# A change to a kernel

A Trainium2 kernel in raw Bass. Each change is traced through the code before it is run; then its result is given, and at the end why.

## The inputs

From the reference program:

~~~python
kernel_name = 'mk_sandwich_d2_jaxref_r8_917bb6'
~~~

The reference program's inputs, by name, type and shape:

~~~text
L0_attn_x: float32 [2, 1024, 256]
L0_attn_wq_codes: float32 [256, 2048]
L0_attn_wq_scales: float32 [8, 2048]
L0_attn_bq: float32 [2048]
L0_attn_wk_codes: float32 [256, 2048]
L0_attn_wk_scales: float32 [8, 2048]
L0_attn_bk: float32 [2048]
L0_attn_wv_codes: float32 [256, 2048]
L0_attn_wv_scales: float32 [8, 2048]
L0_attn_bv: float32 [2048]
L0_attn_wo_codes: float32 [2048, 256]
L0_attn_wo_scales: float32 [64, 256]
L0_attn_bo: float32 [256]
L0_ffn_gate_w: float32 [704, 256]
L0_ffn_up_w: float32 [704, 256]
L0_ffn_down_w: float32 [256, 704]
L0_ffn_gate_s: float32 [704]
L0_ffn_up_s: float32 [704]
L0_ffn_down_s: float32 [256]
L1_attn_w_attn: float32 [256, 768]
L1_attn_b_attn: float32 [768]
L1_attn_w_proj: float32 [256, 256]
L1_attn_b_proj: float32 [256]
L1_ffn_gate_w: float32 [16, 256]
L1_ffn_Wg: float32 [16, 256, 128]
L1_ffn_Wu: float32 [16, 256, 128]
L1_ffn_Wd: float32 [16, 128, 256]
L1_ffn_sWg: float32 [256, 256]
L1_ffn_sWu: float32 [256, 256]
L1_ffn_sWd: float32 [256, 256]
~~~

## The kernel

This version passes the check below. Parts that the changes do not touch are left out, as marked.

~~~python
import itertools
from contextlib import ExitStack
import concourse.bass as bass
from concourse import mybir
F32 = mybir.dt.float32
F32R = mybir.dt.float32r
F16 = mybir.dt.float16
BF16 = mybir.dt.bfloat16
ALU = mybir.AluOpType
ACT = mybir.ActivationFunctionType
AX = mybir.AxisListType
P = 128
BATCH, SEQ, C = 2, 1024, 256
TOK = BATCH * SEQ
TT = TOK // P
KC = C // P
NB = 512
GT = NB // P
# ... lines 19 to 23 left out
IM = 128
INTER0 = 704
N_FFN0 = -(-INTER0 // IM)
N_EXPERT, N_TOP, N_SHARED = 16, 8, 2
# ... lines 28 to 56 left out
def project(nc, out, stationary, moving):
    for kt in range(KC):
        ins = three_passes(nc, out, stationary(kt), moving(kt), start=kt == 0, stop=kt == KC - 1)
    return ins
# ... lines 61 to 92 left out
        self.nc, self.k, self.x, self.load, self.out, self.bank = nc, k, x, load or x is None, out, bank
# ... lines 94 to 98 left out
        small, at = {}, 0
# ... lines 100 to 107 left out
        self.own, self.pool_own = (st.sem(n) for n in ("own", "pool_own"))
# ... lines 109 to 182 left out
    def normalise(self, src, g, done, of=slice(0, GT)):
# ... lines 184 to 266 left out
    def turn(self, pe, g, banks, kts=range(KC)):
        pe.wait_ge(self.x_normed, g + 1)
        for n, kt in enumerate(kts):
# ... lines 270 to 273 left out
    def take_hi(self, act, g, banks, kts=range(KC)):
# ... lines 275 to 278 left out
    def take_lo(self, dve, g, banks, kts=range(KC)):
# ... lines 280 to 319 left out
HP = 2
# ... lines 321 to 324 left out
def attention0_stage(nc, k, name, ins, after, mlp):
    scale = float(D0) ** -0.5
# ... lines 327 to 356 left out
        half, i = divmod(slot, half_tiles)
# ... lines 358 to 361 left out
        half, i = divmod(slot, half_tiles)
# ... lines 363 to 384 left out
        for slot in slots_of(m):
# ... lines 386 to 395 left out
        at = ring_place(m, kind, unit) - 2
        if at < 0:
            return None
        earlier, number = in_ring[at]
        return earlier, number - (m if isinstance(m, int) else 1) * per_pass_of[earlier]
    with ExitStack() as ctx:
# ... lines 402 to 405 left out
        scales = [qk_scales_in[:, 0:nq], qk_scales_in[:, nq:], v_in[:, nq:], wo_in[:, nq:]]
# ... lines 407 to 442 left out
        hi_done, lo_done, lo_done_dve, weighed = (sem(n) for n in ("hi_done", "lo_done", "lo_done_dve", "weighed"))
# ... lines 444 to 477 left out
        last = lambda m: isinstance(m, int) and m == passes - 1
# ... lines 479 to 590 left out
        def _(pool):
# ... lines 592 to 618 left out
            def weights(m, at):
                if not last(m):
                    if at == SCALE_Q:
                        wait(pool, landed_qk, m, 3 * 16, 3 * 16)
                        nc.gpsimd.tensor_tensor(scales[0], scales[0], scale_row[:].broadcast_to([P, nq]),
                                                ALU.mult).then_inc(split, 1)
                    if at in MULTIPLY:
                        which = MULTIPLY[at]
                        if which == 0:
                            wait(pool, split, m, 1, 5)
                        elif which > 1:
                            wait(pool, (landed_v, landed_o)[which - 2], m, 16, 16)
                        nc.gpsimd.tensor_tensor(codes[which], codes[which], scales[which], ALU.mult).then_inc(multiplied, 1)
                    if at in QK_LO:
                        head = QK_LO[at]
                        wait(pool, w_hi_done, m, 3, 1 if head == 0 else 3)
                        wait(pool, qk_done, m, QK, 8 + 4 * (head + 1))
                        hi, lo = (by_row(h[:, 0:2, :, head_cols(head)]) for h in w)
                        nc.gpsimd.tensor_tensor(lo, by_row(qk_codes[:, :, :, head_cols(head)]), f32(hi), ALU.subtract)
                        nc.gpsimd.tensor_scalar(bias_qk[:, head:head + 1], bias_in[:, head:head + 1], scale, 1.0, ALU.mult, ALU.mult)
                        nc.gpsimd.tensor_scalar(bias_qk[:, HP + head:HP + head + 1], bias_in[:, HP + head:HP + head + 1],
                                                1.0, 1.0, ALU.mult, ALU.mult).then_inc(wqk_ready, 1)
                    if at == V_LO:
                        wait(pool, w_hi_done, m, 3, 2)
                        wait(pool, v_taken, m, V, V)
                        values = slice(2 * nq, 3 * nq)
                        nc.gpsimd.tensor_tensor(flat(w[1])[:, values], codes[2], f32(flat(w[0])[:, values]), ALU.subtract)
                        nc.gpsimd.tensor_scalar(bias_v[:], bias_v_in[:], 1.0, 1.0, ALU.mult, ALU.mult).then_inc(wv_ready, 1)
                if not first(m) and at in WO_LO:
                    head = WO_LO[at]
                    wait(pool, wo_hi_done, m, 2, head - 1)
                    nc.gpsimd.tensor_tensor(wo[1][:, head, :], wo_codes(head), f32(wo[0][:, head, :]),
                                            ALU.subtract).then_inc(wo_ready, 1)
# ... lines 652 to 656 left out
            def slot(m, at):
                part = at + 1 - WEIGH_AT
                if there(m, part, PARTS) and not by_dve(m, part):
                    wait(pool, hi_done, m, PARTS, part + 1)
                    split_lo(nc.gpsimd, part, lo_done)
                piece = v_split_at(m, at)
                if piece is not None and there(m, piece, V_PIECES):
                    v_lo(m, piece)
                if at < TILES:
                    weights(m, at)
                if last(m):
                    if at == 0:
                        after.prepare(pool)
                    if at in STATS_ACC:
                        after.early_gpsimd(pool, STATS_ACC[at])
                    if at in ADD_X:
                        after.scale_x(pool, ADD_X[at])
# ... lines 674 to 679 left out
        def _(pe):
# ... lines 681 to 696 left out
            def project_v(m, unit):
# ... lines 698 to 702 left out
                for j in range(2):
                    t = b * ST + 2 * n + j
                    mm = project(nc, bank[:, j * HP * D0:(j + 1) * HP * D0],
# ... lines 706 to 708 left out
            def score(m, tile):
# ... lines 710 to 715 left out
                for c in range(SEQ // NB):
                    mm = three_passes(nc, scores(tile)[:, c, :], [h[:, head, t * P:(t + 1) * P] for h in q],
                                      [h[:, head, c * NB:(c + 1) * NB] for h in key])
                mm.then_inc(score_full, 1)
            def weigh(m, part):
# ... lines 721 to 732 left out
                for kt in (2 * j, 2 * j + 1):
                    mm = three_passes(nc, o_bank(group), [h[:, kt, head_cols(head)] for h in v], probT_part(part, kt),
                                      start=kt == 0, stop=kt == ST - 1)
                mm.then_inc(weighed, 1)
            def output(m, unit):
# ... lines 738 to 745 left out
                for j in range(2):
                    t = part * 2 + j
                    mm = three_passes(nc, bank[:, j * C:(j + 1) * C], [h[:, t * P:(t + 1) * P] for h in o],
                                      [h[:, head, :] for h in wo])
                mm.then_inc(out_full, 1)
            def slot(m, at):
                if there(m, at + 1, TILES):
                    score(m, at + 1)
                if first(m) and at in TURN_AT:
                    g = TURN_AT[at]
                    if g > QG:
                        pe.wait_ge(norm.lo_done, g * KC)
                    norm.turn(pe, g, turn_banks(g)).then_inc(norm.turned, 1)
                for kind, unit in uses_of(m, at):
                    (project_qk if kind == "qk" else project_v if kind == "v" else output)(m, unit)
                if there(m, at - WEIGH_AT, PARTS):
                    weigh(m, at - WEIGH_AT)
                if last(m) and at in TURN_X:
                    g = TURN_X[at]
                    after.turn(pe, g, last_turn_banks(g)).then_inc(after.turned, 1)
            pe.wait_ge(consts, 3 * 16)
            for g in range(QG):
                norm.turn(pe, g, norm.banks(g)).then_inc(norm.turned, 1)
            pe.wait_ge(first_w, 1)
            for c in range(QG):
                pe.wait_ge(norm.lo_done, (c + 1) * KC)
# ... lines 772 to 777 left out
        def _(act):
# ... lines 779 to 791 left out
            def probT_take(m, part):
# ... lines 793 to 797 left out
                nc.scalar.activation(hi, f32(lo), ACT.Copy).then_inc(hi_done, 1)
            def keep_o(m, group):
                wait(act, weighed, m, PARTS, (group + 1) * GT)
                wait(act, out_full, m, OUTS, 2 * group)
                nc.scalar.activation(in_runs(o[0][:]), by_query(o_bank(group)), ACT.Copy).then_inc(o_hi_done, 1)
            def v_hi(m, piece):
# ... lines 804 to 807 left out
                nc.scalar.activation(v[0][:, to, cols], v_whole[:, to, cols], ACT.Copy).then_inc(v_hi_done, 1)
            def weights(m, at):
                if not last(m):
                    if at in QK_HI:
                        head = QK_HI[at]
                        wait(act, multiplied, m, 4, 2 if head == 0 else 3)
                        wait(act, qk_full, m, QK, 8 + 4 * (head + 1))
                        nc.scalar.activation(by_row(w[0][:, 0:2, :, head_cols(head)]), by_row(qk_codes[:, :, :, head_cols(head)]),
                                             ACT.Copy).then_inc(w_hi_done, 1)
                    if at == V_HI:
                        wait(act, multiplied, m, 4, 3)
                        wait(act, v_full, m, V, V)
                        nc.scalar.activation(flat(w[0])[:, 2 * nq:3 * nq], codes[2], ACT.Copy).then_inc(w_hi_done, 1)
                if not first(m) and at in WO_HI:
                    head = WO_HI[at]
                    wait(act, multiplied, m, 4, 0)
                    wait(act, out_full, m, OUTS, 0 if head else -4)
                    nc.scalar.activation(wo[0][:, head, :], wo_codes(head), ACT.Copy).then_inc(wo_hi_done, 1)
            def slot(m, at):
                part = at + 1 - WEIGH_AT
                if there(m, part, PARTS):
                    probT_take(m, part)
                if (at - KEEP_AT) % GT == 0 and there(m, (at - KEEP_AT) // GT, GROUPS):
                    keep_o(m, (at - KEEP_AT) // GT)
                if first(m) and at in TAKE_AT:
                    g = TAKE_AT[at]
                    act.wait_ge(norm.turned, g + 1)
                    norm.take_hi(act, g, turn_banks(g))
                unit = qk_unit(at)
                if unit is not None and there(m, unit, QK):
                    take_qk(m, unit)
                if there(m, at + 1, TILES):
                    exp(m, at + 1)
                if first(m) and at == 0:
                    norm.normalise_x(act, QG + 1)
                piece = v_split_at(m, at)
                if piece is not None and there(m, piece, V_PIECES):
                    v_hi(m, piece)
                if at < TILES:
                    weights(m, at)
                if last(m):
                    if at in NORM_ACC:
                        after.early_scalar(act, NORM_ACC[at])
                    if at in NORM_X:
                        after.normalise_x(act, NORM_X[at])
                    if at == FIRST_HI:
                        nc.scalar.activation(neg_max[:, 0:1], neg_max[:, 0:1], ACT.Silu)
                        mlp.first_hi(act, first_scaled, first_hi)
                    if at in TAKE_X:
                        g = TAKE_X[at]
                        act.wait_ge(after.turned, g + 1)
                        after.take_hi(act, g, last_turn_banks(g))
# ... lines 860 to 869 left out
        def _(dve):
# ... lines 871 to 922 left out
            def slot(m, at):
                if there(m, at, TILES):
                    turn_prob(m, at)
                if (at - 5) % GT == 0 and there(m, (at - 5) // GT, GROUPS):
                    invert(m, (at - 5) // GT)
                if there(m, at + 1, TILES):
                    row_max(m, at + 1)
                if (at - KEEP_AT) % GT == 0 and there(m, (at - KEEP_AT) // GT, GROUPS):
                    o_lo(m, (at - KEEP_AT) // GT)
                if first(m) and at in TAKE_AT:
                    norm.take_lo(dve, TAKE_AT[at], turn_banks(TAKE_AT[at]))
                if first(m) and at == OUT_AT[0]:
                    dve.wait_ge(acc_set, 16 * ST)
                if first(m) and at == OUT_AT[0] + half_tiles:
                    dve.wait_ge(acc_set, 16 * TT)
                for kind, unit in uses_of(m, at):
                    (take_qk_lo if kind == "qk" else take_v if kind == "v" else add_up)(m, unit)
                part = at + 1 - WEIGH_AT
                if there(m, part, PARTS) and by_dve(m, part):
                    dve.wait_ge(hi_done, (passes - 1) * PARTS + part + 1)
                    split_lo(nc.vector, part, lo_done_dve)
                if last(m):
                    if at in STATS_ACC:
                        g = STATS_ACC[at]
                        dve.wait_ge(added, (passes - 1) * OUTS + (6 if g == 0 else 8))
                        after.early_vector(dve, g)
                    if at in ADD_X:
                        after.add_up(dve, ADD_X[at])
                    if at == SCALE_MLP:
                        mlp.scale_first(dve, first_scaled)
                    if at in TAKE_X:
                        after.take_lo(dve, TAKE_X[at], last_turn_banks(TAKE_X[at]))
# ... lines 955 to 967 left out
def f32(ap):
    return ap.bitcast(F32)
class Mlp0:
# ... lines 971 to 973 left out
        self.cols_up, self.cols_down = KC * IM, 2 * KC * IM
# ... lines 975 to 977 left out
        self.scales = st.sb("scales", [P, 2, N_FFN0])
# ... lines 979 to 981 left out
    def load_first(self, sp):
        sp.dma_start(self.first_part, self.w_dram[0]).then_inc(self.landed[0], 16)
        sp.dma_start(self.first_row, self.out_scale.partition_broadcast(P)).then_inc(self.landed[0], 16)
        sp.dma_start(self.scales[:], self.scales_dram.rearrange("s p n -> p s n")).then_inc(self.landed[0], 16)
    def load_second(self, sp):
        sp.dma_start(self.second_part, self.w_dram[1]).then_inc(self.landed[1], 16)
    def scale_down(self, part, row):
        down_in = part[:, self.cols_down:self.cols]
        return self.nc.vector.tensor_tensor(down_in, down_in, row, ALU.mult)
# ... lines 991 to 995 left out
    def first_hi(self, act, scaled, done):
        act.wait_ge(scaled, 1)
        self.nc.scalar.activation(self.first_halves[0], self.first_part, ACT.Copy).then_inc(done, 1)
    def first_lo(self, pool, hi_done):
        pool.wait_ge(hi_done, 1)
        self.nc.gpsimd.tensor_tensor(self.first_halves[1], self.first_part, f32(self.first_halves[0]), ALU.subtract)
    def half_of(self, w, s, at):
        return [h[:, at] for h in self.first_halves] if s == 0 else [h[:, s % N_FFN0, at] for h in w]
    def block(self, before, after, early):
        nc, k = self.nc, self.k
        scales = self.scales
        cols_up, cols_down, cols = self.cols_up, self.cols_down, self.cols
        N = N_FFN0
# ... lines 1009 to 1014 stand in the diff
        COPY = {(c + 1) * N: c for c in range(TOK // NB - 1)}
        NEXT_ACC, NEXT_ACC_ACT, NEXT_ADD = {7: 0, 13: 1}, {8: 0, 14: 1}, {9: 0, 15: 1}
        NEXT_STATS, NEXT_X_ACT, NEXT_TURN = {10: 0, 15: 1}, {11: 0, 16: 1}, {12: 0, 17: 1}
        slots = [("step", 0)]
        for s in range(STEPS):
            slots += [("step", s + 1)] if s + 1 < STEPS else []
            slots += [("x", X_TURN[s])] if s in X_TURN else []
            slots += [("next", NEXT_TURN[s])] if s in NEXT_TURN else []
        slot_at = {what: n for n, what in enumerate(slots)}
        with ExitStack() as ctx:
# ... lines 1025 to 1027 left out
            gate_act, hidden = st.sb("gate_act", [P, 2, NB]), st.sb("hidden", [P, 2, NB])
            hid = st.halves("hid", [P, 2, NB])
            zeros = st.sb("zeros", [1, NB], F32R)
            zeros_set = st.sem("zeros_set")
            row_kept, scaled, w_hi_done, w_ready = (st.sem(n) for n in ("row_kept", "scaled", "w_hi_done", "w_ready"))
            gate_full, up_full, silu_done, prod_done = (
                st.sem(n) for n in ("gate_full", "up_full", "silu_done", "prod_done"))
            hi_done, lo_done, down_full, copied = (st.sem(n) for n in ("hi_done", "lo_done", "down_full", "copied"))
            block = ctx.enter_context(nc.Block())
            slot = lambda what: k.psum[:, 2 * (slot_at[what] % 2):2 * (slot_at[what] % 2) + 2, :]
            down_banks = lambda c: k.psum[:, 4 + 2 * (c % 2):6 + 2 * (c % 2), :]
            down_tile = lambda c, j: k.psum[:, 4 + 2 * (c % 2) + j // 2, j % 2 * C:(j % 2 + 1) * C]
            whole = lambda e: (self.first_part, self.second_part)[e] if e < 2 else staged[:, e - 1, :]
            def wait_slot(pe, what):
                n = slot_at[what]
                if n >= 2:
                    kind, of = slots[n - 2]
                    if kind == "step":
                        pe.wait_ge(prod_done, of + 1)
                    else:
                        pe.wait_ge((before if kind == "x" else after).lo_done, (of + 1) * KC)
            @block.sync
            def _(sp):
                for e in range(2, N):
# ... lines 1052 to 1055 left out
                sp.wait_ge(w_ready, N)
# ... lines 1057 to 1059 left out
            def _(pe):
                def turn(norm, kind, g):
                    wait_slot(pe, (kind, g))
                    norm.turn(pe, g, slot((kind, g))).then_inc(norm.turned, 1)
                def gate_up(s):
                    e, c = part_of(s), chunk_of(s)
                    tokens = slice(c * NB, (c + 1) * NB)
                    x = lambda kt: [h[:, kt, tokens] for h in k.xT]
                    wait_slot(pe, ("step", s))
                    early_halves = e == 0 and c == 0
                    if not early_halves:
                        pe.wait_ge(w_ready, splits_before[e] + 1)
# ... lines 1072 to 1081 stand in the diff
                    pe.wait_ge(hi_done, s + 1)
                    if e == 0 and c >= 2:
                        pe.wait_ge(copied, c - 1)
                    if e == 0 and c == 3:
                        early.leave_banks(pe)
                    if e == 0:
# ... lines 1088 to 1093 stand in the diff
                                             start=False, stop=False)
                    pe.wait_ge(lo_done, s + 1)
                    for j in range(GT):
                        mm = nc.tensor.matmul(down_tile(c, j), hid[1][:, s % 2, j * P:(j + 1) * P], weights[0],
                                              start=False, stop=e == N - 1 and j % 2 == 1)
                    mm.then_inc(down_full, 1)
                gate_up(0)
                for s in range(STEPS):
# ... lines 1102 to 1114 left out
            @block.scalar
            def _(act):
                def split_hi(e):
                    if e > 1:
                        act.wait_ge(scaled, e - 1)
                    nc.scalar.activation(w[0][:, e, :], whole(e), ACT.Copy).then_inc(w_hi_done, 1)
                def silu(s):
                    e = part_of(s)
# ... lines 1123 to 1135 stand in the diff
                                         down_banks(c).rearrange("p a b -> p (a b)"), ACT.Copy).then_inc(copied, 1)
                def take_hi(norm, kind, g):
                    act.wait_ge(norm.turned, g + 1)
                    norm.take_hi(act, g, slot((kind, g)))
                split_hi(SPLIT[-1])
                for s in range(STEPS):
                    silu(s)
                    split_hidden(s)
# ... lines 1144 to 1165 left out
            def _(pool):
                def split_lo(e):
                    pool.wait_ge(w_hi_done, splits_before[e] + 1)
                    nc.gpsimd.tensor_tensor(w[1][:, e, :], whole(e), f32(w[0][:, e, :]), ALU.subtract).then_inc(w_ready, 1)
                nc.gpsimd.memset(f32(zeros[:]), 0.0).then_inc(zeros_set, 1)
                split_lo(SPLIT[-1])
                before.scale_acc(pool, 2)
                after.prepare(pool)
# ... lines 1174 to 1180 stand in the diff
                    if s == 0:
                        before.scale_acc(pool, 3)
                    if s in X_STATS:
                        before.scale_x(pool, X_STATS[s])
                    if s in NEXT_ACC:
                        after.scale_acc(pool, NEXT_ACC[s])
                    if s in NEXT_STATS:
                        after.scale_x(pool, NEXT_STATS[s])
                    early.gpsimd(pool, s)
            @block.vector
            def _(dve):
                def scale_down(e):
# ... lines 1193 to 1202 stand in the diff
                before.stats_acc(dve, 2)
                nc.vector.tensor_copy(row[:], self.first_row).then_inc(row_kept, 1)
                dve.wait_ge(row_kept, 1)
                for s in range(STEPS):
                    product(s)
                    if s + 2 < N:
                        scale_down(s + 2)
                    if s == 0:
                        before.stats_acc(dve, 3)
                    if s - 1 in X_TURN:
                        before.take_lo(dve, X_TURN[s - 1], slot(("x", X_TURN[s - 1])))
                    early.vector(dve, s - 1, 0)
                    if s - 1 in NEXT_TURN:
                        after.take_lo(dve, NEXT_TURN[s - 1], slot(("next", NEXT_TURN[s - 1])))
# ... lines 1217 to 1230 left out
class Moe:
    FIRST_EXPERTS = 6
    STAGED = 5
    def __init__(self, nc, ctx, k, w_dram, router_dram, norm, final):
# ... lines 1235 to 1247 left out
        self.cols_up, self.cols_down = KC * IM, 2 * KC * IM
# ... lines 1249 to 1257 left out
        self.router_landed, self.own, self.r_ready = (st.sem(x) for x in ("router_landed", "own", "r_ready"))
        self.w_hi_done, self.w_ready = ([st.sem(f"{n}_{part}") for part in ("in", "down")] for n in ("w_hi_done", "w_ready"))
        self.gate_full, self.up_full, self.silu_done, self.prod_done = (
            st.sem(x) for x in ("gate_full", "up_full", "silu_done", "prod_done"))
        self.hi_done, self.lo_done, self.down_full, self.acc_done = (
            st.sem(x) for x in ("hi_done", "lo_done", "down_full", "acc_done"))
# ... lines 1264 to 1269 left out
        self.staged, self.w, self.gate_act, self.hidden, self.hid = staged, w, gate_act, hidden, hid
# ... lines 1271 to 1286 left out
    def gate_up(self, pe, p):
# ... lines 1288 to 1290 left out
        pe.wait_ge(self.norm.lo_done, (c + 1) * KC)
        if p >= 2:
            pe.wait_ge(self.prod_done, p - 1)
        x = lambda kt: [h[:, kt, self.tokens(c)] for h in k.xT]
        for bank, first, full in ((0, 0, self.gate_full), (1, self.cols_up, self.up_full)):
            weights = lambda kt: [self.half_of(half, v, slice(first + kt * IM, first + (kt + 1) * IM)) for half in range(2)]
            project(nc, k.psum[:, self.slots[p % 2][bank], :], weights, x).then_inc(full, 1)
    def down_tile(self, j):
        return self.k.psum[:, self.down_banks[j // 2], j % 2 * C:(j % 2 + 1) * C]
    def down(self, pe, p):
# ... lines 1301 to 1303 left out
        for j in range(GT):
            if j in waits:
                pe.wait_ge(self.lo_done, waits[j])
            if p and j % 2 == 0:
                pe.wait_ge(self.acc_done, 2 * p - 1 + j // 2)
            mm = three_passes(self.nc, self.down_tile(j), [h[p % 2][:, j * P:(j + 1) * P] for h in self.hid],
                              [self.half_of(half, v, slice(self.cols_down, self.cols)) for half in range(2)])
            if j % 2:
                mm.then_inc(self.down_full, 1)
    def logits(self, pe, c, bank):
        pe.wait_ge(self.norm.lo_done, (c + 1) * KC)
        if c:
            pe.wait_ge(self.wide_taken, c)
        mm = project(self.nc, self.k.psum[0:N_EXPERT, bank, :], lambda kt: [r[:, kt, :] for r in self.r],
                     lambda kt: [h[:, kt, self.tokens(c)] for h in self.k.xT])
        mm.then_inc(self.wide_full, 1)
# ... lines 1320 to 1324 left out
    def turn_logits(self, pe, b, bank):
        pe.wait_ge(self.wide_taken, (b + 1) * BATCH_GROUPS)
        for t in range(b * TT // BATCH, (b + 1) * TT // BATCH):
            c, j = t // GT, t % GT
            mm = self.nc.tensor.transpose(self.k.psum[:, bank, t * N_EXPERT:(t + 1) * N_EXPERT],
                                          self.wide[0:N_EXPERT, c % 2, j * P:(j + 1) * P], self.k.ident[0:N_EXPERT, 0:N_EXPERT])
        mm.then_inc(self.logits_full, 1)
    def turn(self, pe, g):
        self.norm.turn(pe, g, self.k.psum[:, self.aux[0]:self.aux[1] + 1, :]).then_inc(self.norm.turned, 1)
    def tensor(self, pe, p):
# ... lines 1335 to 1338 left out
        if p in self.TURN:
            if self.TURN[p] > BATCH_GROUPS:
                pe.wait_ge(self.norm.lo_done, self.TURN[p] * KC)
            self.turn(pe, self.TURN[p])
        if p in self.LOGITS:
            pe.wait_ge(self.norm.lo_done, TT // GT * KC)
# ... lines 1345 to 1350 left out
    def split_hi(self, act, v, part):
        cols = self.part_cols[part]
        act.wait_ge(self.landed[v % self.STAGED], 16 * (v // self.STAGED + 1))
        if v >= 2 and part == 0:
            act.wait_ge(self.up_full, self.last_step[v - 2] + 1)
        elif v >= 2:
            act.wait_ge(self.down_full, 2 * (self.last_step[v - 2] + 1))
        self.nc.scalar.activation(self.half_of(0, v, cols), self.staged[v % self.STAGED][:, cols],
                                  ACT.Copy).then_inc(self.w_hi_done[part], 1)
    def silu(self, act, p):
        act.wait_ge(self.gate_full, p + 1)
        if p >= 2:
            act.wait_ge(self.prod_done, p - 1)
        self.nc.scalar.activation(self.gate_act[p % 2], self.k.psum[:, self.slots[p % 2][0], :], ACT.Silu).then_inc(self.silu_done, 1)
    def hidden_hi(self, act, p):
        for count, at in self.parts_of(p):
            act.wait_ge(self.prod_done, count)
            if p >= 2:
                act.wait_ge(self.down_full, 2 * (p - 1))
            self.nc.scalar.activation(self.hid[0][p % 2][:, at], self.hidden[p % 2][:, at], ACT.Copy).then_inc(self.hi_done, 1)
    def minus_exp(self, act, b, bank):
        scores = self.logits_of(b, bank)
        act.wait_ge(self.logits_full, b + 1)
        self.nc.scalar.activation(scores, scores, ACT.Exp, scale=-1.0).then_inc(self.exp_ready, 1)
# ... lines 1375 to 1412 left out
    def hidden_lo(self, pool, p):
        if p >= len(self.steps):
            return
        for count, at in self.parts_of(p):
            pool.wait_ge(self.hi_done, count)
            self.nc.gpsimd.tensor_tensor(self.hid[1][p % 2][:, at], self.hidden[p % 2][:, at], f32(self.hid[0][p % 2][:, at]),
                                         ALU.subtract).then_inc(self.lo_done, 1)
# ... lines 1420 to 1435 left out
    def product(self, dve, p):
        dve.wait_ge(self.silu_done, p + 1)
        dve.wait_ge(self.up_full, p + 1)
        if p >= 2:
            dve.wait_ge(self.lo_done, p - 1)
        for count, at in self.parts_of(p):
            self.nc.vector.tensor_tensor(self.hidden[p % 2][:, at], self.k.psum[:, self.slots[p % 2][1], at], self.gate_act[p % 2][:, at],
                                         ALU.mult).then_inc(self.prod_done, 1)
    def add_up(self, dve, p):
        e, c, v = self.steps[p]
        for j in range(GT):
            if j % 2 == 0:
                dve.wait_ge(self.down_full, 2 * p + j // 2 + 1)
# ... lines 1449 to 1475 left out
        link.step(dve, nc.vector.scalar_tensor_tensor(out=rest, in0=rest, scalar=0.0, in1=self.score[:, tiles, :],
                                                      op0=ALU.is_lt, op1=ALU.mult))
# ... lines 1478 to 1506 left out
HG = 4
HEAD_ROWS = P // HG
# ... lines 1509 to 1512 left out
def attention1_stage(nc, k, name, ins, mlp, previous, before, after, moe):
# ... lines 1514 to 1519 left out
    QUADS = len(quads)
# ... lines 1521 to 1523 left out
    MAX_BANKS, RING, RING_FROM, PROBS = 3, 4, 3, 12
# ... lines 1525 to 1578 left out
    SECOND_BANKS_FROM = 18
# ... lines 1580 to 1583 left out
    for step, job in in_order:
        base = 4 if step >= SECOND_BANKS_FROM else 6
        if job[0] == "max":
            banks = (base, base + 1)
        else:
            banks = (base + sum(j[0] != "max" and (t >= SECOND_BANKS_FROM) == (step >= SECOND_BANKS_FROM)
# ... lines 1590 to 1592 left out
        has.update((bank, job) for bank in banks)
# ... lines 1594 to 1596 left out
        half, r = g // QUADS, g % QUADS
# ... lines 1598 to 1633 left out
    with ExitStack() as ctx:
# ... lines 1635 to 1684 left out
        def stack(pe, of, c, pair, banks):
            pe.wait_ge(qk_lo, of * chunks + c + 1)
            for half_of in range(2):
                for which in range(2):
                    at = slice(which * ROWS, (which + 1) * ROWS)
                    mm = nc.tensor.matmul(banks[which], to_stack[at, (which * pairs + pair) * 2 + half_of, :],
# ... lines 1691 to 1693 left out
        def place_shift(pe, of, c, misc):
            pe.wait_ge(shift_ready, of * chunks + c + 1)
            for t in range(GT):
                mm = nc.tensor.matmul(misc[:, t * P:(t + 1) * P], shift[:, t, :], ident_r[:], start=True, stop=True)
            return mm
        def maxima(pe, half, n, pair_of_fills, banks):
# ... lines 1700 to 1703 left out
            for i, pair in enumerate(range(pairs) if unit_packed(u) else (pair_of_fills,)):
                to = [bank[:, i * width:(i + 1) * width] for bank in banks]
                for h in range(2):
                    mm = nc.tensor.matmul(to[h], q[half % 2][pair][rows(h), t * P:(t + 1) * P],
# ... lines 1708 to 1710 left out
                if unit_masked(u):
                    for part_of_mask in range(2):
                        for h in range(2):
                            mm = nc.tensor.matmul(to[h][:, width - P:width], ident_half[rows(h), part_of_mask, :],
# ... lines 1715 to 1764 left out
        class Early:
# ... lines 1766 to 1805 left out
            def tensor(self, pe, step, when):
                for job in early_jobs.get(step, ((), ()))[when]:
                    kind, n, part = job
                    self.wait_banks(pe, had_before[job])
                    banks = [k.psum[:, bank, :] for bank in early_bank[job]]
# ... lines 1811 to 1835 left out
            def vector(self, dve, step, when):
# ... lines 1837 to 1844 left out
                for job in early_jobs.get(step, ((), ()))[when]:
                    kind, n, part = job
                    banks = [k.psum[:, bank, :] for bank in early_bank[job]]
# ... lines 1848 to 1891 left out
        slot = lambda g, h: (g * HG + h) % PROBS
# ... lines 1893 to 1897 left out
        moe.lend(staged=[rows_of(v_all)[:, n * moe.cols:(n + 1) * moe.cols] for n in range(moe.STAGED)],
                 w=[[of[0][n][:, 0:moe.cols] for n in range(2)] for of in (q, key)],
                 gate_act=[v[0][:].rearrange("p a b c -> p (a b c)")[:, chunk(n)] for n in range(2)],
                 hidden=[moe_hidden[:, n, :] for n in range(2)], hid=[[x[:, n, :] for n in range(2)] for x in qk],
# ... lines 1902 to 1919 left out
        def make_y(eng, tensor_tensor, of, c, parts=range(2)):
# ... lines 1921 to 1957 left out
        def _(pool):
# ... lines 1959 to 1968 left out
            def hide_later(g):
                c, kt = quads[g % QUADS]
# ... lines 1971 to 2017 left out
        def _(pe):
# ... lines 2019 to 2037 left out
            def weigh_v(g):
# ... lines 2039 to 2048 left out
                for h in range(HG):
                    mm = nc.tensor.matmul(o_bank[h * HEAD_ROWS:(h + 1) * HEAD_ROWS, q0:], v[half % 2][:, kt, h, :],
                                          probT[:, slot(g, h), q0:], start=kt == 0, stop=kt == (c + 1) * GT - 1)
                mm.then_inc(weighed, 1)
            def project_v(b, n, bank):
                pe.wait_ge(wv_ready, 1)
                for j in range(2):
                    t = b * ST + 2 * n + j
                    mm = project(nc, bank[:, j * C:(j + 1) * C], lambda kt: [x[:, kt, t * P:(t + 1) * P] for x in k.xT],
                                 lambda kt: [x[:, kt, :] for x in wv])
                return mm
            def small(g, in_front):
                for n, (kind, of, c, part) in enumerate(jobs(g)):
# ... lines 2062 to 2067 left out
                    if kind == "project":
                        mm = project_qk(pe, of, c, misc)
# ... lines 2070 to 2074 left out
                    elif kind in ("turn", "turn_after"):
                        mm = (before if kind == "turn" else after).turn(pe, of, misc.unsqueeze(1), (part,))
                    elif kind == "v":
                        pe.wait_ge(before.lo_done, (of * BATCH_GROUPS + part // 2 + 1) * KC)
                        mm = project_v(of, part, misc)
                    elif kind == "shift":
                        mm = place_shift(pe, of, c, misc)
                    elif kind == "sums":
                        pe.wait_ge(o_done, at + 1)
                        for t in range(GT):
                            mm = nc.tensor.matmul(misc[:, t * HG:(t + 1) * HG], o[:, c, t * P:(t + 1) * P], sum_rows[:, of % 2, :],
                                                  start=True, stop=True)
                    elif kind == "spread":
                        pe.wait_ge(widened, at + 1)
                        for t in range(GT):
                            mm = nc.tensor.transpose(misc[:, t * P:(t + 1) * P],
                                                     wide[:, t * HG:(t + 1) * HG, :].rearrange("p h n -> p (h n)"), k.ident[:])
                    else:
                        pe.wait_ge(wp_ready, 1)
                        pe.wait_ge(y_split, splits(of, c))
                        for j in range(2):
                            t = 2 * part + j
                            mm = three_passes(nc, misc[:, j * C:(j + 1) * C], [x[:, t * P:(t + 1) * P] for x in y],
                                              [x[:, of % passes // 2, :] for x in wp])
                    mm.then_inc(misc_full, 1)
# ... lines 2100 to 2132 left out
        def _(act):
            def exp(g, h):
                c, kt = quads[g % QUADS]
# ... lines 2136 to 2138 left out
                if shared(g):
                    act.wait_ge(scores_full, g * HG + h + 3)
                    both = ring_bank(("score", g * HG + h))[:, 0:2 * width_of(g)].rearrange("p (i n) -> p i n", i=2)
                    nc.scalar.activation(probT[:, slot(g, h):slot(g, h) + 3:2, q0:], both, ACT.Exp,
                                         scale=float(D1) ** -0.5).then_inc(exp_done, 2)
                    return
                act.wait_ge(scores_full, g * HG + h + 1)
                nc.scalar.activation(probT[:, slot(g, h), q0:], score_bank(g, h), ACT.Exp,
                                     scale=float(D1) ** -0.5).then_inc(exp_done, 1)
            def copy_o(of, c):
# ... lines 2149 to 2151 left out
                nc.scalar.activation(o[:, c, :], o_bank, ACT.Copy).then_inc(o_done, 1)
            def step(g):
# ... lines 2154 to 2161 left out
                for n, (kind, of, c, part) in enumerate(jobs(g)):
# ... lines 2163 to 2174 left out
                    if kind == "spread":
                        act.wait_ge(misc_full, use + 1)
                        nc.scalar.activation(factor, misc_bank(use), ACT.Copy).then_inc(spread_done, 1)
# ... lines 2178 to 2205 left out
        def _(dve):
            def small(g):
                for n, (kind, of, c, part) in enumerate(jobs(g)):
# ... lines 2209 to 2219 left out
                    elif kind in ("turn", "turn_after"):
                        norm = before if kind == "turn" else after
                        norm.take_lo(dve, of, misc.unsqueeze(1), (part,))
                        dve.wait_ge(norm.lo_done, of * KC + part + 1)
# ... lines 2224 to 2290 left out
def build(nc, ins, out):
    with ExitStack() as ctx:
# ... lines 2293 to 2297 left out
        k.xT = [sb(f"xT_{h}", [P, KC, TOK], F32R) for h in ("hi", "lo")]
        k.ident = sb("ident_sb", [P, P])
        k.psum = ctx.enter_context(nc.psum_tensor("psum", [P, 8, NB], F32))
        k.x = sb("x_sb", [P, TT, C])
        half = TT // GT // BATCH
# ... lines 2303 to 2312 left out
def kernel(**inputs):
    import numpy as np
    import concourse.bacc as bacc
    from concourse.bass_utils import run_bass_kernel_spmd
    given = {n: np.asarray(a) for n, a in inputs.items()}
    l0 = {n[len("L0_attn_"):]: a for n, a in given.items() if n.startswith("L0_attn_")}
    def chunks(gate, up, down):
        cut = [a.reshape(KC, P, -1, IM).transpose(2, 1, 0, 3).reshape(-1, P, KC * IM) for a in (gate, up)]
        return np.concatenate([*cut, down.reshape(-1, IM, C)], axis=2)
    def pad_hidden(a):
        return np.pad(a, [(0, N_FFN0 * IM - INTER0)] + [(0, 0)] * (a.ndim - 1))
    arrays = {"x": l0["x"].reshape(TOK, C)}
    by_pass = H0 // HP
    def in_part(a):
        return a.reshape(KC, P, by_pass, HP * D0).transpose(2, 1, 0, 3).reshape(by_pass, P, -1)
    def out_part(a):
        return a.reshape(by_pass, HP, P, C).transpose(0, 2, 1, 3).reshape(by_pass, P, -1)
    w0 = {n: [(out_part if n == "o" else in_part)(a) for a in (l0[f"w{n}_codes"], np.repeat(l0[f"w{n}_scales"], FP4_BLOCK, axis=0))]
          for n in "qkvo"}
    arrays["w_qkvo"] = np.concatenate([w0["q"][0], w0["k"][0], w0["q"][1], w0["k"][1], *w0["v"], *w0["o"]], axis=2)
    by_head = [l0[f"b{n}"].reshape(by_pass, HP, D0).transpose(0, 2, 1) for n in "qk"]
    arrays["b_qkv"] = np.concatenate([*by_head, np.repeat(l0["bv"].reshape(by_pass, 1, HP * D0), P, axis=1)], axis=2)
# ... lines 2335 to 2341 stand in the diff
    qk = w_attn[:, :2 * C].reshape(KC, P, 2, passes, HG * D1)
    arrays["w_attn"] = qk.transpose(3, 1, 0, 2, 4).reshape(passes, P, KC * P)
    arrays["b_qk"] = b_attn[:2 * C].reshape(2, passes, HG * D1).transpose(1, 0, 2).reshape(passes, P, 1)
    arrays["w_v"] = w_attn[:, 2 * C:].reshape(KC, P, C).transpose(1, 0, 2).reshape(P, KC * C)
    arrays["b_v"] = b_attn[2 * C:]
    w_proj = given["L1_attn_w_proj"].reshape(passes // 2, 2, HG, D1, C).transpose(0, 2, 1, 3, 4)
    arrays["w_proj"] = w_proj.reshape(passes // 2, P, C).transpose(1, 0, 2).reshape(P, -1)
    arrays["b_proj"] = given["L1_attn_b_proj"]
    arrays["router"] = given["L1_ffn_gate_w"].T.reshape(KC, P, N_EXPERT).transpose(1, 0, 2)
    side_by_side = lambda a: a.transpose(1, 0, 2).reshape(C, N_EXPERT * IM)
    arrays["moe_w"] = np.concatenate([
        chunks(given["L1_ffn_sWg"], given["L1_ffn_sWu"], given["L1_ffn_sWd"]),
        chunks(side_by_side(given["L1_ffn_Wg"]), side_by_side(given["L1_ffn_Wu"]),
               given["L1_ffn_Wd"].reshape(N_EXPERT * IM, C))])
    arrays["ident"] = np.eye(P, dtype=np.float32)
    query, later_key = np.arange(P).reshape(2, ROWS)[:, :, None], np.arange(P)
    pad = np.zeros((2, ROWS, P), np.float32)
    both = lambda a: np.tile(a.transpose(1, 0, 2), (2, 1, 1)).reshape(P, 2 * P)
    arrays["ones_key"] = np.zeros((2, ROWS, HG // 2), np.float32)
    for pair in range(HG // 2):
        arrays["ones_key"][:, SHIFT_ROWS[pair]:SHIFT_ROWS[pair] + 2, pair] = 1
    arrays["ones_key"] = arrays["ones_key"].reshape(P, HG // 2)
    arrays["mask"] = both(np.where(later_key > query, np.float32(-1e30), pad))
    arrays["ident_half"] = both(np.where(later_key == query, np.float32(1), pad))
# ... lines 2366 to 2374 left out
    arrays = {f"in_{n}": np.ascontiguousarray(a) for n, a in arrays.items()}
# ... lines 2376 to 2381 left out
~~~

## The check

Each version is built for the chip and then run in the instruction-level simulator with its race detector on. The run must end, and the outputs must be finite and agree with the reference within bounds. A version can fail by a data race, a semaphore race, a deadlock, NaN or inf, wrong values, a read of memory that it has not written, or a refusal by the build. The simulator fills memory that was never written with NaN and refuses most reads of bytes that still belong to an earlier tile.

## Change 1, to the kernel above

~~~diff
--- before.py
+++ after.py
@@ -1009,6 +1009,11 @@
         STEPS = TOK // NB * N
         part_of = lambda s: s % N
         chunk_of = lambda s: s // N
+        HALF_NB = NB // 2
+        sides = (slice(0, P // 2), slice(P // 2, P))
+        narrow = lambda s: part_of(s) == N - 1
+        tokens_of = lambda s: HALF_NB if narrow(s) else NB
+        silus_before = lambda s: s + s // N
         X_ADD, X_STATS, X_ACT, X_TURN = {3: 2, 7: 3}, {4: 2, 8: 3}, {5: 2, 9: 3}, {7: 2, 11: 3}
         SPLIT = {-1: 1, 0: 2, 1: 3, 2: 4, 3: 5, 4: 0}
         splits_before = {e: n for n, e in enumerate(SPLIT.values())}
@@ -1072,10 +1077,22 @@
                     pe.wait_ge(before.lo_done, (c + 1) * KC)
                     weights = lambda at: self.half_of(w, s, at)
                     banks = slot(("step", s))
-                    project(nc, banks[:, 0, :], lambda kt: weights(slice(kt * IM, (kt + 1) * IM)),
-                            x).then_inc(gate_full, 1)
-                    project(nc, banks[:, 1, :], lambda kt: weights(slice(cols_up + kt * IM, cols_up + (kt + 1) * IM)),
-                            x).then_inc(up_full, 1)
+                    gates = lambda kt: weights(slice(kt * IM, (kt + 1) * IM))
+                    ups = lambda kt: weights(slice(cols_up + kt * IM, cols_up + (kt + 1) * IM))
+                    if narrow(s):
+                        for half, (cols_of, full) in enumerate(((gates, gate_full), (ups, up_full))):
+                            at = slice(c * NB + half * HALF_NB, c * NB + (half + 1) * HALF_NB)
+                            project(nc, banks[:, half, 0:HALF_NB], cols_of, lambda kt: [h[:, kt, at] for h in k.xT]).then_inc(full, 1)
+                        return
+                    project(nc, banks[:, 0, :], gates, x).then_inc(gate_full, 1)
+                    project(nc, banks[:, 1, :], ups, x).then_inc(up_full, 1)
+                def narrow_down(c, buffer, weights, lo_of):
+                    for j in range(GT // 2):
+                        for of, weight in ((0, 0), (0, 1)) if lo_of is None else ((lo_of, 0),):
+                            for side in range(2):
+                                mm = nc.tensor.matmul(down_tile(c, side * GT // 2 + j), hid[of][sides[side], buffer, j * P:(j + 1) * P],
+                                                      weights[weight][sides[side], :], start=False, stop=of == 1 and j == 1)
+                    return mm
                 def down(s):
                     e, c = part_of(s), chunk_of(s)
                     weights = self.half_of(w, s, slice(cols_down, cols))
@@ -1088,6 +1105,11 @@
                         pe.wait_ge(zeros_set, 1)
                         for bank in range(2):
                             nc.tensor.matmul(down_banks(c)[:, bank, :], zeros[:, 0:P], zeros[:], start=True, stop=False)
+                    if narrow(s):
+                        narrow_down(c, s % 2, weights, lo_of=None)
+                        pe.wait_ge(lo_done, s + 1)
+                        narrow_down(c, s % 2, weights, lo_of=1).then_inc(down_full, 1)
+                        return
                     for j in range(GT):
                         for half in range(2):
                             nc.tensor.matmul(down_tile(c, j), hid[0][:, s % 2, j * P:(j + 1) * P], weights[half],
@@ -1123,13 +1145,21 @@
                     act.wait_ge(gate_full, s + 1)
                     if s >= 2:
                         act.wait_ge(prod_done, s - 1)
+                    if narrow(s):
+                        for side in range(2):
+                            if side:
+                                act.wait_ge(up_full, s + 1)
+                            nc.scalar.activation(gate_act[sides[side], s % 2, 0:HALF_NB],
+                                                 slot(("step", s))[sides[side], side, 0:HALF_NB], ACT.Silu,
+                                                 scale=scales[sides[side], 0, e:e + 1]).then_inc(silu_done, 1)
+                        return
                     nc.scalar.activation(gate_act[:, s % 2, :], slot(("step", s))[:, 0, :], ACT.Silu,
                                          scale=scales[:, 0, e:e + 1]).then_inc(silu_done, 1)
                 def split_hidden(s):
                     act.wait_ge(prod_done, s + 1)
                     if s >= 2:
                         act.wait_ge(down_full, s - 1)
-                    nc.scalar.activation(hid[0][:, s % 2, :], hidden[:, s % 2, :], ACT.Copy).then_inc(hi_done, 1)
+                    nc.scalar.activation(hid[0][:, s % 2, 0:tokens_of(s)], hidden[:, s % 2, 0:tokens_of(s)], ACT.Copy).then_inc(hi_done, 1)
                 def copy_out(c):
                     act.wait_ge(down_full, (c + 1) * N)
                     nc.scalar.activation(k.acc[:, c * GT:(c + 1) * GT, :].rearrange("p t n -> p (t n)"),
@@ -1174,7 +1204,8 @@
                 early.prepare_gpsimd(pool)
                 for s in range(STEPS):
                     pool.wait_ge(hi_done, s + 1)
-                    nc.gpsimd.tensor_tensor(hid[1][:, s % 2, :], hidden[:, s % 2, :], f32(hid[0][:, s % 2, :]),
+                    of = slice(0, tokens_of(s))
+                    nc.gpsimd.tensor_tensor(hid[1][:, s % 2, of], hidden[:, s % 2, of], f32(hid[0][:, s % 2, of]),
                                             ALU.subtract).then_inc(lo_done, 1)
                     if s in SPLIT:
                         split_lo(SPLIT[s])
@@ -1193,10 +1224,20 @@
                     dve.wait_ge(self.landed[min(e, 3)], 16 if e < 3 else 16 * (N - 3))
                     self.scale_down(whole(e), row[:]).then_inc(scaled, 1)
                 def product(s):
-                    dve.wait_ge(silu_done, s + 1)
-                    dve.wait_ge(up_full, s + 1)
                     if s >= 2:
                         dve.wait_ge(lo_done, s - 1)
+                    if narrow(s):
+                        e = part_of(s)
+                        for side in range(2):
+                            dve.wait_ge(silu_done, silus_before(s) + side + 1)
+                            mul = nc.vector.scalar_tensor_tensor(out=hidden[sides[side], s % 2, 0:HALF_NB],
+                                                                 in0=slot(("step", s))[sides[1 - side], side, 0:HALF_NB],
+                                                                 scalar=scales[sides[side], 1, e:e + 1],
+                                                                 in1=gate_act[sides[side], s % 2, 0:HALF_NB], op0=ALU.mult, op1=ALU.mult)
+                        mul.then_inc(prod_done, 1)
+                        return
+                    dve.wait_ge(silu_done, silus_before(s) + 1)
+                    dve.wait_ge(up_full, s + 1)
                     nc.vector.scalar_tensor_tensor(out=hidden[:, s % 2, :], in0=slot(("step", s))[:, 1, :],
                                                    scalar=scales[:, 1, part_of(s):part_of(s) + 1], in1=gate_act[:, s % 2, :],
                                                    op0=ALU.mult, op1=ALU.mult).then_inc(prod_done, 1)
@@ -2335,7 +2376,13 @@
     arrays["bo"] = l0["bo"]
     arrays["ffn0_w"] = chunks(*(pad_hidden(given[f"L0_ffn_{n}_w"]).T for n in ("gate", "up")),
                               pad_hidden(given["L0_ffn_down_w"].T))
+    last, own = arrays["ffn0_w"][-1], IM // 2
+    in_gate, in_up = (last[:, n * KC * IM:(n + 1) * KC * IM].reshape(P, KC, IM)[:, :, 0:own] for n in range(2))
+    arrays["ffn0_w"][-1] = np.concatenate([
+        np.concatenate([in_gate, in_up], axis=2).reshape(P, -1), np.concatenate([in_up, in_gate], axis=2).reshape(P, -1),
+        np.concatenate([last[0:own, 2 * KC * IM:], last[0:own, 2 * KC * IM:]])], axis=1)
     arrays["ffn0_scales"] = np.stack([pad_hidden(given[f"L0_ffn_{n}_s"]).reshape(N_FFN0, IM).T for n in ("gate", "up")])
+    arrays["ffn0_scales"][:, own:, -1] = arrays["ffn0_scales"][:, 0:own, -1]
     arrays["down_s"] = given["L0_ffn_down_s"]
     w_attn, b_attn = given["L1_attn_w_attn"], given["L1_attn_b_attn"]
     passes = H1 // HG
~~~

### Trace

1. Hunks in order.
   - Block constants: `HALF_NB`=256, `sides` = partitions 0-63 and 64-127, `narrow(s)` for s = 5, 11, 17, 23 (N = ceil(704/128) = 6, STEPS = 24), `silus_before(s)` = s + s//6.
   - PE `gate_up`: the narrow step writes banks 0 and 1 of the slot, columns 0:256, with `gate_full` and `up_full` still incremented once each.
   - PE `narrow_down`: 64-row matmuls from `hid` and the down weights into `down_tile`.
   - PE `down`: the narrow branch, with the `lo_done` wait and `down_full`.
   - ACT `silu`: two half-partition activations, each incrementing `silu_done`; `split_hidden` is limited to 256 columns.
   - Pool: the low half is limited to 256 columns.
   - DVE `product`: the `lo_done` wait moves first; the narrow branch has two multiplies and one `prod_done`.
   - Host: the last chunk of `ffn0_w` and the last column of `ffn0_scales` are repacked.

2. Host layout. 704 = 5*128 + 64, so the last chunk has 64 real columns. `in_gate` and `in_up` are [128, 2, 64]. Joining on axis 2 gives [128, 2, 128], reshaped to [128, 256]: per kt, the first block is gate then up and the second is up then gate. Down is rows 0:64 twice, [128, 256]. The total is 768 columns, as before. The concatenation is built before it is assigned over `last`. Scales are [2, 128, 6], and rows 64: of column 5 become copies of rows 0:64. `scale_down` multiplies the columns of every partition by `row`, so both copies of the down weights are scaled.

3. Gate and up at s=5 (c=0). Half 0 uses `gates` with tokens 0:256: bank 0 rows 0-63 hold gate and rows 64-127 hold up, for the first half. Half 1 uses `ups` with tokens 256:512: bank 1 rows 0-63 hold up and rows 64-127 hold gate, for the second half. Does the lambda over `at` bind late? `project` consumes it within the same iteration, so it sees the right value. At s=23, c=3, the ranges are 1536:1792 and 1792:2048, inside TOK=2048. Columns 256:512 of the banks are not written in this step, and the narrow branches read only `0:HALF_NB`.

4. Silu. Side 0 waits `gate_full` >= 6 and reads bank 0 partitions 0-63: gate, first half. Side 1 waits `up_full` >= 6 and reads bank 1 partitions 64-127: gate, second half. Each scale pointer is on the same partitions as its input and output. Could side 0 collide with PE still filling bank 1? The banks differ; the Trainium skill's PSUM page puts a collision at one bank and quadrant.

5. Product. Side 0 reads bank 0 partitions 64-127 (up, first half) with gate_act 0-63; side 1 reads bank 1 partitions 0-63 (up, second half) with gate_act 64-127. The pairing of tokens and columns is right on both sides. Is an input at partition 64 with an output at 0 legal? `in0` is in PSUM; `in1` and the scalar are both in SBUF at the same start partition. The VectorE page's refusal concerns SBUF inputs whose start partitions differ, and its held model treats a change of quadrant as a stall. There is only one PSUM tensor input, and the output is SBUF.

6. `silu_done` counts. Steps 0-4 give 5. The narrow s=5 gives 6 and 7; DVE waits 5+0+1=6, then 7. At s=6, `silus_before` = 7 and the wait is 8, which is step 6's single increment. At s=11: 11+1=12, so waits 13 and 14; increments before it are 7+5=12. At s=23: 23+3=26, waits 27 and 28; increments before it are 3*7+5=26. The counts agree, and all increments come from ACT.

7. The narrow product no longer waits on `up_full`. Side 0 needs bank 0 only, and its first `silu_done` follows ACT's `gate_full` wait. Side 1's `silu_done` follows ACT's `up_full` wait. Order is carried through ACT. While DVE reads bank 0 partitions 64-127, ACT may read bank 1 partitions 64-127: a different bank, hence no conflict.

8. `prod_done` is on the second multiply only. Does it cover the first? Both are on VectorE, whose queue the skill describes as strict FIFO, and the second additionally follows a later wait. They write disjoint partitions. So `prod_done` >= s+1 admits `split_hidden` over all 128 partitions of 256 columns, and `wait_slot` may reuse the banks after it.

9. Could moving `dve.wait_ge(lo_done, s - 1)` first deadlock? At s=5 it needs lo of step 3, which depends on `hi_done` 4 and `prod_done` 4, issued earlier by DVE. No dependency on silu of step 5 exists there. The same set of waits was needed before, so only their order changed.

10. Hidden halves. ACT writes `hid[0]` columns 0:256 after `prod_done` s+1 and `down_full` s-1; Pool subtracts the same 256 columns. `narrow_down` reads j=0,1, columns 0:256. Nothing unwritten or left from step s-2 is read. At s=7 the full step reuses buffer 1 after `down_full` >= 6, which is step 5's down.

11. Down. Side 0, j goes to `down_tile(c, j)`, bank 0 of the pair; side 1, j goes to tile 2+j, bank 1. Tokens match: side 1 holds tokens 256:512, tiles 2 and 3. Operands are [64, 128] by [64, 256], both from the same start partition, 0 or 64, legal row groups. The passes are hi*hi, hi*lo and lo*hi, as the full step has.

12. Do the two row tiles write one bank at once? The skill warns that different row tiles must not touch one PSUM bank together. Side 0 always addresses bank 0 and side 1 always bank 1, in both calls, so concurrent row tiles stay apart. Earlier 128-row matmuls into these banks occupy every row group, and the following down goes to the other bank pair.

13. Accumulation flags. `start=False` throughout; the zero matmul at e==0 opened both banks at all 512 columns. `stop` is set for of=1, j=1 on each side, hence once in each bank. `down_full` sits on the last matmul, side 1; TensorE matmuls complete in program order by the skill, so side 0's bank is finished too. `copy_out` waits (c+1)*6, still one increment per step.

14. Lines 1102-1114 and 1144-1165 are left out; the semaphores other code could share (`prod_done`, `down_full`, `hi_done`, `lo_done`) keep one increment per step, so counts based on them stand. The only count altered is `silu_done`, whose printed waits were all converted. No space is added.

15. Weighing: no fault was found. The riskiest new access is the cross-partition read `in0=slot(("step", s))[sides[1 - side], side, 0:HALF_NB]`, closed by its being the sole PSUM operand and by `dve.wait_ge(silu_done, silus_before(s) + side + 1)`. Next is the concurrent row tiling, closed by `side * GT // 2 + j` giving each side its own bank. The forecast is that the version passes.

Verdict before the run: it passes the check (chance of passing: 88 in 100).

### Result

The version passed the check.

## Why change 1 passed

A near version failed with a data race:

~~~text
PsumBankConflict: PSUM bank conflict (core 0): Activation READ(psum) and the earlier PE WRITE(psum) both use PSUM bank 2, partitions 0-31, and nothing orders them: the earlier instruction is PE instruction #5546 and engine Activation is only synchronized with PE instructions through #5540.
Prior Instruction I-6195 :  PE Matmult out=[dt.float32@psum_set+1280:[[4096, 128], [1, 256]]] in=[dt.float32r@xT_hi_set+2304:[[4096, 128], [1, 256]], dt.float32r@mlp0_w_lo_set+4224:[[4608, 128], [1, 128]]] start_tensor_calc=False stop_tensor_calc=True tile_size=(128, 128) tile_position=(0, 0)  update:S[mlp0_up_full]++1
[cut]
~~~

From that version to this one:

~~~diff
--- before.py
+++ after.py
@@ -1012,5 +1012,4 @@
         HALF_NB = NB // 2
         sides = (slice(0, P // 2), slice(P // 2, P))
-        half_tokens = lambda half: slice(half * HALF_NB, (half + 1) * HALF_NB)
         narrow = lambda s: part_of(s) == N - 1
         tokens_of = lambda s: HALF_NB if narrow(s) else NB
@@ -1084,5 +1083,5 @@
                         for half, (cols_of, full) in enumerate(((gates, gate_full), (ups, up_full))):
                             at = slice(c * NB + half * HALF_NB, c * NB + (half + 1) * HALF_NB)
-                            project(nc, banks[:, 0, half_tokens(half)], cols_of, lambda kt: [h[:, kt, at] for h in k.xT]).then_inc(full, 1)
+                            project(nc, banks[:, half, 0:HALF_NB], cols_of, lambda kt: [h[:, kt, at] for h in k.xT]).then_inc(full, 1)
                         return
                     project(nc, banks[:, 0, :], gates, x).then_inc(gate_full, 1)
@@ -1152,5 +1151,5 @@
                                 act.wait_ge(up_full, s + 1)
                             nc.scalar.activation(gate_act[sides[side], s % 2, 0:HALF_NB],
-                                                 slot(("step", s))[sides[side], 0, half_tokens(side)], ACT.Silu,
+                                                 slot(("step", s))[sides[side], side, 0:HALF_NB], ACT.Silu,
                                                  scale=scales[sides[side], 0, e:e + 1]).then_inc(silu_done, 1)
                         return
@@ -1233,5 +1232,5 @@
                             dve.wait_ge(silu_done, silus_before(s) + side + 1)
                             mul = nc.vector.scalar_tensor_tensor(out=hidden[sides[side], s % 2, 0:HALF_NB],
-                                                                 in0=slot(("step", s))[sides[1 - side], 0, half_tokens(side)],
+                                                                 in0=slot(("step", s))[sides[1 - side], side, 0:HALF_NB],
                                                                  scalar=scales[sides[side], 1, e:e + 1],
                                                                  in1=gate_act[sides[side], s % 2, 0:HALF_NB], op0=ALU.mult, op1=ALU.mult)
~~~

The narrow step broke most easily where the first silu starts while PE still computes the second projection. Of the two projections' semaphores, ACT waits only for `gate_full` before side 0; `act.wait_ge(up_full, s + 1)` runs only for side 1.

That early start is safe because `banks[:, half, 0:HALF_NB]` puts each half in its own bank. ACT's `slot(("step", s))[sides[side], side, 0:HALF_NB]` reads the first bank on side 0 while PE writes the second. DVE's `in0` takes the same bank index.

The near version kept both halves in one bank: `banks[:, 0, half_tokens(half)]`. Disjoint columns do not help. The Trainium skill's PSUM page places a collision at one bank and one 32-partition quadrant, and the message applies the same test: bank 2, partitions 0-31.

The named write starts at 1280 = 2*512 + 256, the second half of bank 2, and increments `mlp0_up_full`. Its `xT_hi` offset 2304 = 2048 + 256 is kt 1, tokens from 256: chunk 0, step 5, whose slot starts at bank 2. It is PE #5546, six matmuls (two kt, three passes) past #5540, through which Activation is synchronized: one whole projection unordered. The reader is likely the side 0 silu; the message does not print it.

The trace in hindsight. The forecast was right, and no step's conclusion is false. One sentence of step 9 is not exact: "The same set of waits was needed before" holds for the full steps, but the narrow product drops its `up_full` wait and adds a second `silu_done` wait, as steps 6 and 7 show; the answer on deadlock stands. Step 4 decided it: side 0 of the silu may overlap PE's second projection, and only the different bank makes that safe, exactly what the near version lacked. Step 7 carries the same point to DVE and ACT.

Recounted and correct: `silu_done` waits of 6 and 7 at s=5, 13 and 14 at s=11, 27 and 28 at s=23; 26 increments before s=23.

Step 14 leans partly on left-out lines, where another wait on `silu_done` could have stood; the pass settles that for the simulator. The pass also settles for the simulator the cross-partition PSUM read of step 5 and the row tiles of step 12; neither was run on a chip.

To carry over. When a change lets one engine read the first half of a result while PE still writes the second, check that the halves lie in different PSUM banks (or quadrants), since disjoint columns of one bank still collide.
